# A change to a kernel

A Trainium2 kernel in raw Bass. Each change is traced through the code before it is run; then its result is given, and at the end why.

## The inputs

The reference program's inputs, by name, type and shape:

~~~text
L0_attn_x: float32 [16, 512, 128]
L0_attn_Wq: float32 [128, 128]
L0_attn_bq: float32 [128]
L0_attn_Wk: float32 [128, 128]
L0_attn_bk: float32 [128]
L0_attn_Wv: float32 [128, 128]
L0_attn_bv: float32 [128]
L0_attn_Wo: float32 [128, 128]
L0_attn_bo: float32 [128]
L0_ffn_gate_w: float32 [8, 128]
L0_ffn_w1: float32 [8, 512, 128]
L0_ffn_w2: float32 [8, 128, 512]
L0_ffn_w3: float32 [8, 512, 128]
~~~

## The kernel

This version passes the check below. Parts that the changes do not touch are left out, as marked.

~~~python
from contextlib import ExitStack
import numpy as np
import concourse.bass as bass
from concourse import mybir
P = 128
NB, L, D = 16, 512, 128
NH = 16
DK = D // NH
NT = NB * L
QC = L // P
HG = 4
NG = NH // HG
VW = 32
PARTS = 3
KR = PARTS * PARTS * DK
MR = 2
E, F = 8, 512
FC = F // P
HALVES = 2
TK = HALVES * P
REGION = NT + TK
FULL = 2 * NT // TK - (E - 1)
TILES = FULL + (2 * NT - FULL * TK) // P + E - 1
ROUTED = NB - 3
FIRST = 2 * ROUTED * L // TK - (E - 1)
ROW = 132
SKIP = 1 << 20
IDLE = 24
EPS = 1e-5
JITTER2 = 0.02
SCALE = float(1.0 / np.sqrt(np.float32(DK)))
BIG = 3.0e38
def layer(nc, xT, x, wqT, wkT, wvT, woT, bq, bk, bv, bo, gateT, w1T, w3T, w2T, out):
    f32, bf16, i32 = mybir.dt.float32, mybir.dt.bfloat16, mybir.dt.int32
    ALU, ACT, AXX = mybir.AluOpType, mybir.ActivationFunctionType, mybir.AxisListType.X
    parts_d = nc.dram_tensor("parts_d", [2, 2, PARTS, DK, NH * L], bf16).ap()
    y_d = nc.dram_tensor("y_d", [2 * NT, D], f32).ap()
    rows_d = nc.dram_tensor("rows_d", [E * REGION + E * TK, ROW], f32).ap()
# ... lines 39 to 42 left out
    with ctx:
        def sb(name, shape, dt=f32):
            return ctx.enter_context(nc.sbuf_tensor(name + "_sb", shape, dt))
        def sem(name):
            return ctx.enter_context(nc.semaphore(name))
        regions = [sb(f"region{n}", [P, E * F]) for n in range(4)]
        QS = [regions[n][:, :].bitcast(bf16).rearrange("p (h q) -> p h q", h=NH) for n in (0, 1)]
        KS = [regions[n][:, :].bitcast(bf16).rearrange("p (h q) -> p h q", h=NH) for n in (2, 3)]
        W1, W3, W2 = regions[0], regions[2], regions[1]
        pt_flat = [sb(f"probs{n}", [P, HG * QC * L]) for n in range(2)]
        PT = [t[:, :].rearrange("p (j c q) -> p j c q", j=HG, c=QC) for t in pt_flat]
# ... lines 54 to 69 left out
        VE = [sb(f"values{n}", [P, QC, NH, VW]) for n in range(2)]
# ... lines 71 to 75 left out
        TN = sb("TN", [P, NG, L // VW, VW])
# ... lines 77 to 85 left out
        LL = sb("logits", [P, 2, QC, E])
# ... lines 87 to 91 left out
        H = sb("H", [P, 2, QC, E])
# ... lines 93 to 104 left out
        XE = [sb(f"sent{n}", [P, QC, 2, ROW]) for n in range(2)]
# ... lines 106 to 108 left out
                                                for n in ("vareps", "negmean", "rstd", "shift"))
        f_stats = sb("final_stats", [P, 2, QC, 6])
        partition = sb("partition", [P, 1])
        tab = sb("tab", [1, 5, TILES])
        tabc = sb("tabc", [1, 7, E])
        padded = sb("padded", [1, 2, 2 * E])
        tabi, end_i = sb("tabi", [1, E], i32), sb("end_i", [1, E], i32)
        row0_i = sb("row0_i", [1, TILES], i32)
        woff_i = sb("woff_i", [1, TILES], i32)
        def psum(name, banks):
            return ctx.enter_context(nc.psum_tensor(name, [P, banks, L], f32))
        mx_ps = [psum(f"mx_ps{n}", 2) for n in range(2)]
        ring_ps = [psum(f"ring_ps{n}", 1) for n in range(3)]
        acc_ps = psum("acc_ps", 1)
        def carve(n, at, words):
            return pt_flat[n][:, at:at + words]
        RING, YRING = 6, 3
        values_flat = VE[0][:, :, :, :].rearrange("p c h v -> p (c h v)")
        XG = [values_flat[:, n * HALVES * ROW:(n + 1) * HALVES * ROW].rearrange("p (w r) -> p w r", w=HALVES)
              for n in range(RING)]
        parts_flat = [t[:, :, :].rearrange("p t q -> p (t q)").bitcast(f32) for t in qk_parts]
        XGT = [parts_flat[1][:, n * TK:(n + 1) * TK] for n in range(2)]
        at = 0
        SG = [carve(0, at + n * FC * TK, FC * TK).rearrange("p (c q) -> p c q", c=FC) for n in range(2)]
        at += 2 * FC * TK
        HH = [carve(0, at + n * FC * TK, FC * TK).rearrange("p (c q) -> p c q", c=FC) for n in range(2)]
        at += 2 * FC * TK
        YO = [carve(0, at + n * TK, TK).rearrange("p (w d) -> p w d", w=HALVES) for n in range(YRING)]
        W1T, W3T = ([t[:, :] for t in ts] for ts in (xT_sb, full))
        up_ps, lin_ps = (mx_ps[n][:, :, :].rearrange("p k (c q) -> p (k c) q", q=TK) for n in range(2))
        xgt_ps, y_ps = ring_ps[0][:, 0, :], ring_ps[1][:, 0, :]
        def tile_by_expert(first, last):
            words = (last - first) * E
            return [parts_flat[0][0:1, n * words:(n + 1) * words].rearrange("p (t e) -> p t e", e=E) for n in range(2)]
        FRING, RRING = 6, 4
        def carve3(n):
            return carve(1, n * L, L).rearrange("p (c d) -> p c d", c=QC)
        Y0, Y1 = ([carve3(FRING * k + n) for n in range(FRING)] for k in range(2))
        RES = [carve3(2 * FRING + n) for n in range(RRING)]
        sum_ps = [mx_ps[n // 2][:, n % 2, :] for n in range(4)]
        s_weights_qk, s_weights_qk_last = sem("weights_qk"), 16 * 2
        s_biases_qk = sem("biases_qk")
        s_weights, s_weights_last = sem("weights"), 16 * 8
        s_const, s_woh = sem("constants"), sem("halved_wo")
        s_pre, s_logits, s_mags = sem("gate_sum_step"), sem("logits_done"), sem("magnitudes_done")
        s_ones, s_const_dve = sem("rows_of_ones"), sem("constants_dve")
        s_pool_const, s_warm = sem("pool_constant"), sem("functions_loaded")
        s_xT, s_x = [sem(f"xT_loaded{n}") for n in range(2)], sem("x_loaded")
        s_split, s_split_step = sem("qk_split"), sem("qk_split_step")
        s_k0_split, s_k0_step = sem("first_k_split"), sem("first_k_split_step")
        s_parts_stored = [sem(f"{n}_parts_stored") for n in "qk"]
        s_qk_loaded, UNIT_LOADS = [sem(f"qk_loaded{n}") for n in range(2 * NG)], 16 * 2 * PARTS
        s_v_step = sem("values_without_key0")
        s_mx_ready, s_mx_done = sem("mx_ready"), sem("mx_done")
        s_m_split, s_m_split_step = sem("m_split"), sem("m_split_step")
        s_m_loaded = [sem(f"m_loaded{n}") for n in range(2)]
        s_ring_ready, s_ring_done = sem("ring_ready"), sem("ring_done")
        s_pv_ready, s_acc_drained = sem("pv_ready"), sem("acc_drained")
        s_norm, s_at = sem("norm_step"), sem("attn_transposed")
        s_xb, s_ysum = sem("x_plus_bo"), sem("residual_sum")
        s_ln, s_rstd = sem("ln_step"), sem("rstd_done")
# ... lines 170 to 173 left out
        s_w13, s_w2 = sem("expert_weights_in"), sem("expert_weights_out")
        s_xg = [sem(f"xg_loaded{n}") for n in range(RING)]
        s_xgt_ready, s_xgt = sem("xgt_ready"), sem("xgt_drained")
        s_up, s_lin, s_silu, s_h = sem("up_ready"), sem("lin_ready"), sem("silu_done"), sem("h_done")
        s_w_copied = sem("tile_weights_copied")
        s_y_ready, s_y = sem("y_ready"), sem("y_drained")
        s_y_out = [sem(f"y_scattered{n}") for n in range(YRING)]
        s_f_in = [sem(f"final_loaded{n}") for n in range(FRING)]
        s_f_step, s_f_rstd, s_f_sum = sem("final_step"), sem("final_rstd"), sem("final_sum")
# ... lines 183 to 185 left out
        UNITS, STEPS = NB * NG, 2 * QC
        PERIODS = range(-3 * NG, NB * NG)
        def is_unit(u):
            return 0 <= u < UNITS
        def is_seq(b):
            return 0 <= b < NB
        BEHIND = {(0, 5): ("px", -2), (1, 3): ("v0", 1), (1, 5): ("v1", 1), (2, 3): ("wo0", -1), (2, 5): ("wo1", -1),
                  (3, 1): ("q", 3), (3, 5): ("k", 3)}
        ONCE = {(-2 * NG, 0): ("gc", 0), (-2 * NG + 1, 0): ("gw", 0)}
        ROUTE = {(0, 1): 0, (0, 2): 1, (0, 3): 2, (0, 4): 3, (1, 1): 4, (1, 6): 5}
# ... lines 196 to 213 left out
        TAIL_RING = {(1, 1): ("px", NB - 2), (4, 0): ("wo0", NB - 1), (4, 1): ("wo1", NB - 1),
                     (15, 1): ("px", NB - 1)}
        TAIL = ring_count
# ... lines 217 to 219 left out
        def bank_of(n):
            return ring_ps[n % 3 if n < TAIL else 2][:, 0, :]
        def qk_loaded(u):
            return s_qk_loaded[u % (2 * NG)], UNIT_LOADS * (u // (2 * NG) + 1)
        def split_no(b, which):
            return 2 * b + which - (b > 0)
        def split_done(b, which):
            return (s_k0_split, 1) if (b, which) == (0, 1) else (s_split, split_no(b, which) + 1)
        def halves(t):
            return HALVES if t < FULL else 1
        def rows_in(t):
            return s_xg[t % RING], 16 * (t // RING + 1)
        def rows_out(t):
            return s_y_out[t % YRING], 16 * sum(halves(n) for n in range(t % YRING, t + 1, YRING))
        def is_tile(t):
            return 0 <= t < TILES
        SPARE, SENT = 16, 16 * 2 * QC
        NORM, LN, RT, SENT_STEPS, OFFS = 6, 2 * QC, 20, QC + 3, QC + 1
        block = ctx.enter_context(nc.Block())
        @block.sync
        def _(sp):
            def load_xT(b):
                if is_seq(b - 2):
                    sp.wait_ge(s_ring_ready, ring_at["v1", b - 2] + 1)
                sp.dma_start(xT_sb[b % 2][:, :], xT[:, b * L:(b + 1) * L]).then_inc(s_xT[b % 2], 16)
# ... lines 245 to 254 left out
            def load_x(b):
                if is_seq(b - 1):
                    sp.wait_ge(s_ysum, b)
                sp.dma_start(x_sb[:, :, :], x_b[b]).then_inc(s_x, 16)
            def store_parts(b, which):
                sp.wait_ge(*split_done(b, which))
                if is_seq(b - 2):
                    for g in range(NG):
                        sp.wait_ge(*qk_loaded(NG * (b - 2) + g))
                sp.dma_start(parts_d[b % 2, which].rearrange("t d (h q) -> (d h) t q", q=L),
                             qk_parts[which][:, :, :]).then_inc(s_parts_stored[which], 16)
# ... lines 266 to 284 left out
            def move_negmax(u):
                b, g = divmod(u, NG)
                sp.wait_ge(s_m_split, u + 1)
                for t in range(MR):
                    sp.dma_start(QS[b % 2][KR + t:KR + t + 1, HG * g:HG * (g + 1), :]
                                 .rearrange("o h (c q) -> o (h c) q", c=QC),
                                 negmax_parts[u % 2][:, t, :]).then_inc(s_m_loaded[u % 2], 16)
            def load_weights(u, s_loaded, *weights):
                sp.wait_ge(s_ring_ready, ring_at["st", u, 15] + 1)
                words = slice(E * F // NG * (u % NG), E * F // NG * (u % NG + 1))
                for dst, src in weights:
                    sp.dma_start(dst[:, words], src[:, words]).then_inc(s_loaded, 16)
# ... lines 297 to 317 left out
            def pad_ends():
                sp.wait_ge(s_ends, 1)
                for e in range(E):
                    end = sp.value_load(end_i[0:1, e:e + 1], min_val=0, max_val=E * REGION - TK)
                    sp.dma_start(rows_d[bass.ds(end, TK), :].rearrange("(w p) r -> p w r", w=HALVES),
                                 padrow[:, :].unsqueeze(1).to_broadcast([P, HALVES, ROW])).then_inc(s_pad, 16)
            load_x(NB - 1)
            sp.wait_ge(s_scattered, SPARE + SENT * ROUTED)
            sp.wait_ge(s_tab_done, 1)
            sp.wait_ge(s_pv_ready, UNITS - NG)
            for t in range(TILES):
                if t == RING:
# ... lines 330 to 336 left out
                if t >= RING:
                    sp.wait_ge(*rows_out(t - RING))
                row = sp.value_load(row0_i[0:1, t:t + 1], min_val=0, max_val=E * REGION + (E - 1) * TK)
                sp.dma_start(XG[t % RING][:, 0:halves(t), :], rows_d[bass.ds(row, P * halves(t)), :]
                             .rearrange("(w p) r -> p w r", p=P)).then_inc(s_xg[t % RING], 16)
            for t in range(TILES - YRING, TILES):
                sp.wait_ge(*rows_out(t))
            sp.wait_ge(s_pv_ready, UNITS)
            def final_load(b):
                if b >= FRING:
                    sp.wait_ge(s_f_sum, b - FRING + 1)
                for s, rows in enumerate((Y0, Y1)):
                    sp.dma_start(rows[b % FRING], y_f[s, b]).then_inc(s_f_in[b % FRING], 16)
            def final_store(b):
                sp.wait_ge(s_f_norm, b + 1)
                sp.dma_start(out_f[b], RES[b % RRING]).then_inc(s_f_stored[b % RRING], 16)
# ... lines 353 to 362 left out
        def _(pe):
            def ring_bank(*what):
                n = ring_at[what]
                if n >= 3:
                    pe.wait_ge(s_ring_done, n - 2 if n < TAIL else n)
                return bank_of(n)
# ... lines 369 to 381 left out
            def scores(u, i):
                b, g = divmod(u, NG)
                h, c = HG * g + i // QC, i % QC
                bank = ring_bank("st", u, i)
                if i == 0:
                    pe.wait_ge(s_m_loaded[u % 2], 16 * MR * (u // 2 + 1))
                nc.tensor.matmul(bank, KS[b % 2][0:KR + MR, h, P * c:P * (c + 1)],
                                 QS[b % 2][0:KR + MR, h, :], start=True, stop=True).then_inc(s_ring_ready, 1)
            def values(u, c):
                b, g = divmod(u, NG)
                if c == 0:
                    if u > 0:
                        pe.wait_ge(s_acc_drained, u)
                    pe.wait_ge(s_ring_done, ring_at["st", u, 15] + 1)
                    pe.wait_ge(s_v_step, 3 * (b + 1))
                for j in range(HG):
                    last = nc.tensor.matmul(acc_ps[VW * j:VW * (j + 1), 0, :], VE[b % 2][:, c, HG * g + j, :],
                                            PT[u % 2][:, j, c, :], start=(c == 0), stop=(c == QC - 1))
                if c == QC - 1:
                    last.then_inc(s_pv_ready, 1)
            def negmax_to_rows(u):
                bank = ring_bank("mT", u)
                pe.wait_ge(s_mx_done, STEPS * (u + 1))
                nc.tensor.transpose(bank[0:HG * QC, 0:P], rowmax[u % 2][:, :], ident[:, :])\
                  .then_inc(s_ring_ready, 1)
# ... lines 407 to 468 left out
            def tile_in(t):
                pe.wait_ge(*rows_in(t))
                for w in range(halves(t)):
                    last = nc.tensor.transpose(xgt_ps[:, TK * (t % 2) + P * w:TK * (t % 2) + P * (w + 1)],
                                               XG[t % RING][:, w, 0:P], ident[:, :])
                last.then_inc(s_xgt_ready, 1)
            def tile_up(t):
                pe.wait_ge(s_xgt, t + 1)
                pe.wait_ge(s_w_copied, 2 * t + 1)
                if t >= 1:
                    pe.wait_ge(s_silu, t)
                for c in range(FC):
                    n = P * halves(t)
                    last = nc.tensor.matmul(up_ps[:, c, 0:n], W1T[t % 2][:, P * c:P * (c + 1)], XGT[t % 2][:, 0:n],
                                            start=True, stop=True)
                last.then_inc(s_up, 1)
            def tile_lin(t):
                pe.wait_ge(s_w_copied, 2 * t + 2)
                if t >= 1:
                    pe.wait_ge(s_h, t)
                for c in range(FC):
                    n = P * halves(t)
                    last = nc.tensor.matmul(lin_ps[:, c, 0:n], W3T[t % 2][:, P * c:P * (c + 1)], XGT[t % 2][:, 0:n],
                                            start=True, stop=True)
                last.then_inc(s_lin, 1)
            def tile_down(t):
                if t == FIRST:
                    pe.wait_ge(s_tab_done, 3)
                expert = pe.value_load(woff_i[0:1, t:t + 1], min_val=0, max_val=(E - 1) * F)
                if t == 0:
                    pe.wait_ge(s_w2, 16 * NG)
                pe.wait_ge(s_h, t + 1)
                if t >= 2:
                    pe.wait_ge(s_y, t - 1)
                for w in range(halves(t)):
                    at = TK * (t % 2) + D * w
                    for c in range(FC):
                        last = nc.tensor.matmul(y_ps[:, at:at + D], HH[t % 2][:, c, P * w:P * (w + 1)],
                                                W2[:, bass.ds(expert + c * D, D)], start=(c == 0), stop=(c == FC - 1))
                last.then_inc(s_y_ready, 1)
            def beside(t, place):
                if t == 0:
                    for c in (0, 1) if place == 0 else (2, 3):
                        values(UNITS - 1, c)
                if (t, place) in TAIL_RING:
                    behind(*TAIL_RING[t, place])
            pe.wait_ge(s_tab_done, 1)
            pe.wait_ge(s_ring_done, TAIL)
            pe.wait_ge(s_mx_done, STEPS * UNITS)
            tile_in(0)
            for t in range(TILES + 1):
                if is_tile(t):
                    tile_up(t)
                beside(t, 0)
                if is_tile(t + 1):
                    tile_in(t + 1)
                if is_tile(t - 1):
                    tile_down(t - 1)
                if is_tile(t):
                    tile_lin(t)
                beside(t, 1)
            for n in range(IDLE):
                nc.tensor.matmul(acc_ps[:, 0, :], KS[1][:, 0, 0:P], KS[1][:, 0, :], start=True, stop=True)
            for b in range(NB):
                pe.wait_ge(s_f_in[b % FRING], 16 * 2 * (b // FRING + 1))
                if b >= 4:
                    pe.wait_ge(s_f_norm, b - 3)
                for n, part in enumerate((Y0, Y1)):
                    last = nc.tensor.matmul(sum_ps[b % 4], ident[:, :], part[b % FRING].rearrange("p c d -> p (c d)"),
                                            start=(n == 0), stop=(n == 1))
                last.then_inc(s_f_sum, 1)
        @block.scalar
        def _(act):
            for dst, src in ((bq_sb, bq), (bk_sb, bk)):
                nc.scalar.dma_start(dst[:, :], src).then_inc(s_biases_qk, 16)
            act.wait_ge(s_pool_const, 1)
            nc.scalar.activation(warm[:, :], ones[:, 0:1], ACT.Identity).then_inc(s_warm, 1)
            act.wait_ge(s_biases_qk, 16 * 2)
            def ring_bank(*what):
                act.wait_ge(s_ring_ready, ring_at[what] + 1)
                return bank_of(ring_at[what])
            def exp_chunk(u, i):
                if i == 0 and u >= 2:
                    act.wait_ge(s_pv_ready, u - 1)
                nc.scalar.activation(PT[u % 2][:, i // QC, i % QC, :], ring_bank("st", u, i),
                                     ACT.Exp, scale=SCALE).then_inc(s_ring_done, 1)
            def negmax_rows(u):
                if u >= 2:
                    act.wait_ge(s_m_split, u - 1)
                nc.scalar.activation(negmax[u % 2][:, :], ring_bank("mT", u)[0:HG * QC, 0:P], ACT.Copy)\
                  .then_inc(s_ring_done, 1)
            def behind(name, b):
                if name == "gc":
# ... lines 562 to 598 left out
            def load_first_queries(u):
                act.wait_ge(s_parts_stored[0], 16)
                act.wait_ge(s_ones, 1)
                for a in range(PARTS):
                    rows = slice(PARTS * DK * a, PARTS * DK * (a + 1))
                    nc.scalar.dma_start(QS[0][rows, HG * u:HG * (u + 1), :],
                                        parts_d[0, 0, a, :, HG * u * L:HG * (u + 1) * L].unsqueeze(1)
                                        .to_broadcast([DK, PARTS, HG * L])).then_inc(qk_loaded(u)[0], 16)
            def magnitudes(b):
                act.wait_ge(s_logits, b + 1)
                if b > 0:
                    act.wait_ge(s_rt, RT * b)
                nc.scalar.activation(mags[:, :, :], LL[:, 0, :, :], ACT.Abs).then_inc(s_mags, 1)
            def routing_exp(b):
                act.wait_ge(s_rt, RT * b + 8)
                nc.scalar.activation(expd[:, :, :, :], dist[:, :, :, :], ACT.Exp, scale=-1.0).then_inc(s_expd, 1)
# ... lines 615 to 638 left out
            def copy_weights(t):
                if t >= 2:
                    act.wait_ge(s_lin, t - 1)
                if t == FIRST:
                    act.wait_ge(s_tab_done, 3)
                expert = act.value_load(woff_i[0:1, t:t + 1], min_val=0, max_val=(E - 1) * F)
                for to, held in ((W1T, W1), (W3T, W3)):
                    nc.scalar.activation(to[t % 2], held[:, bass.ds(expert, F)], ACT.Copy, scale=2.0)\
                      .then_inc(s_w_copied, 1)
            def tile_in(t):
                act.wait_ge(s_xgt_ready, t + 1)
                n = P * halves(t)
                nc.scalar.activation(XGT[t % 2][:, 0:n], xgt_ps[:, TK * (t % 2):TK * (t % 2) + n], ACT.Copy)\
                  .then_inc(s_xgt, 1)
# ... lines 653 to 658 left out
            for t in range(TILES):
# ... lines 660 to 662 left out
                if t == 0:
                    act.wait_ge(s_pv_ready, UNITS - 1)
                n = P * halves(t)
                nc.scalar.activation(SG[t % 2][:, :, 0:n], up_ps[:, :, 0:n], ACT.Silu).then_inc(s_silu, 1)
# ... lines 667 to 684 left out
        def _(dve):
            V = nc.vector
            step_of = [0]
            def cst(ins):
                step_of[0] += 1
                ins.then_inc(s_const_dve, 1)
                dve.wait_ge(s_const_dve, step_of[0])
            two_ones = float(np.array([0x3F803F80], np.uint32).view(np.float32)[0])
            V.memset(regions[2][64:P, :], two_ones).then_inc(s_ones, 1)
            def clear(n):
                cst(V.memset(VE[n][:, :, :, :], 0.0))
                cst(V.memset(VE[n][:, :, :, 2 * DK], 1.0))
                cst(V.memset(VE[n][:, :, :, 2 * DK + 1], 1.0))
                cst(V.tensor_scalar(VE[n][:, 0, :, 2 * DK + 1], VE[n][:, 0, :, 2 * DK + 1], notkey0[:, 0:1],
                                    None, ALU.mult))
                cst(V.memset(XE[n][:, :, :, :], 0.0))
# ... lines 701 to 713 left out
            def maxima(u, k):
                n = STEPS * u + k
                if k == 0 and u >= 2:
                    dve.wait_ge(s_ring_ready, ring_at["mT", u - 2] + 1)
                dve.wait_ge(s_mx_ready, n + 1)
                V.tensor_reduce(rowmax[u % 2][:, 2 * k:2 * k + 2], mx_ps[n % 2][:, :, :], axis=AXX, op=ALU.max,
                                negate=True).then_inc(s_mx_done, 1)
            def sums_by_query(u):
                b, g = divmod(u, NG)
                if g == 0 and b > 0:
                    dve.wait_ge(s_norm, NORM * b)
                dve.wait_ge(s_pv_ready, u + 1)
                V.transpose(TN[:, g, :, :].rearrange("p c v -> p (c v)"), acc_ps[:, 0, :]).then_inc(s_acc_drained, 1)
            SUMS = TN[:, :, :, :].rearrange("p g c v -> p (g c) v")
            z, z2 = SUMS[:, :, 2 * DK], SUMS[:, :, 2 * DK + 1]
            r1, r2 = recips[:, 0, :], recips[:, 1, :]
            def reciprocals(b):
                dve.wait_ge(s_acc_drained, NG * (b + 1))
                V.scalar_tensor_tensor(out=r2, in0=z, scalar=1e-9, in1=z2, op0=ALU.mult, op1=ALU.max)\
                 .then_inc(s_norm, 1)
                V.reciprocal(r1, z).then_inc(s_norm, 1)
                dve.wait_ge(s_norm, NORM * b + 1)
                V.reciprocal(r2, r2).then_inc(s_norm, 1)
            def attn_to_rows(b):
                dve.wait_ge(s_norm, NORM * (b + 1))
                if b > 0:
                    dve.wait_ge(s_ring_ready, ring_at["wo1", b - 1] + 1)
                V.transpose(attnT[:, :], attn[:, :, :, :].rearrange("p c g d -> p (c g d)")).then_inc(s_at, 1)
            def ln_stats(b):
                dve.wait_ge(s_ysum, b + 1)
                for c in range(QC):
                    V.bn_stats(stats[:, c, :], ysum[:, c, :]).then_inc(s_ln, 1)
            def ln_moments(b):
                if b > 0:
                    dve.wait_ge(s_sent_step, SENT_STEPS * (b - 1) + QC)
                for c in range(QC):
                    dve.wait_ge(s_ln, LN * b + c + QC)
                    V.bn_aggr(meanvar[:, c, :], stats[:, c, :]).then_inc(s_ln, 1)
            H1, H2 = H[:, 0, :, :], H[:, 1, :, :]
            L1, L2 = LL[:, 0, :, :], LL[:, 1, :, :]
            def per_chunk(x):
                return x.unsqueeze(2).to_broadcast([P, QC, E])
            def per_choice(x):
                return x.unsqueeze(1).to_broadcast([P, 2, QC, E])
            def route(rb, part):
                par = rb % 2
                def rt(n):
                    dve.wait_ge(s_rt, RT * rb + n)
                def best(s, step):
                    V.tensor_reduce(top[:, s, :], LL[:, s, :, :], axis=AXX, op=ALU.max).then_inc(s_rt, 1)
                    rt(step + 1)
                    V.scalar_tensor_tensor(out=dist[:, s, :, :], in0=LL[:, s, :, :], scalar=-1.0,
                                           in1=per_chunk(top[:, s, :]), op0=ALU.mult, op1=ALU.add).then_inc(s_rt, 1)
                def first_of_best(s, step):
                    rt(step)
                    V.scalar_tensor_tensor(out=absl[:, :, :], in0=dist[:, s, :, :], scalar=0.0, in1=rev[:, :, :],
                                           op0=ALU.is_equal, op1=ALU.mult).then_inc(s_rt, 1)
                    rt(step + 1)
                    V.tensor_reduce(rank[:, :], absl[:, :, :], axis=AXX, op=ALU.max).then_inc(s_rt, 1)
# ... lines 773 to 776 left out
                elif part == 1:
# ... lines 778 to 780 left out
                    V.scalar_tensor_tensor(out=L2, in0=H1, scalar=-BIG, in1=L1,
                                           op0=ALU.mult, op1=ALU.add).then_inc(s_rt, 1)
                    rt(6)
                    best(1, 6)
                elif part == 2:
# ... lines 786 to 788 left out
                    rt(11)
                    V.tensor_tensor(Hs[:, :, :], H1, H2, ALU.add).then_inc(s_rt, 1)
                elif part == 3:
                    dve.wait_ge(s_mags, rb + 1)
# ... lines 793 to 795 left out
                    V.scalar_tensor_tensor(out=kept[:, :, :, :], in0=factor[:, :, :, :], scalar=JITTER2,
                                           in1=dist[:, :, :, :], op0=ALU.mult, op1=ALU.is_ge).then_inc(s_rt, 1)
                elif part == 4:
                    rt(14)
# ... lines 800 to 802 left out
                    rt(15)
                    V.tensor_reduce(wsum[:, :, :], factor[:, :, :, :], axis=AXX, op=ALU.add).then_inc(s_rt, 1)
                    rt(16)
                    if is_seq(rb - 2):
# ... lines 807 to 809 left out
                else:
                    dve.wait_ge(s_offs, OFFS * (rb + 1))
                    V.tensor_tensor(place[:, :, :], prefix[:, 0, :, :], offs[:, 0:QC, :], ALU.add).then_inc(s_rt, 1)
                    rt(18)
                    V.tensor_tensor(factor[:, :, :, :], H[:, :, :, :], per_choice(place[:, :, :]), ALU.mult)\
# ... lines 815 to 818 left out
            def tb(ins):
                step_of_tab[0] += 1
                ins.then_inc(s_tab, 1)
                dve.wait_ge(s_tab, step_of_tab[0])
            cnt, tiles, cum, taken, move, upto, start = (tabc[:, n, :] for n in range(7))
            tile_no, expert, row0, woff = (tab[:, n, :] for n in range(4))
            def whole_tiles(n, rows):
                tb(V.tensor_copy(tabi[:, :], n))
                tb(V.tensor_scalar(tabi[:, :], tabi[:, :], rows.bit_length() - 1, None, ALU.logical_shift_right))
                tb(V.tensor_copy(tiles, tabi[:, :]))
            def running_sum():
                of, into = padded[:, 0, :], padded[:, 1, :]
                tb(V.tensor_copy(of[:, E:2 * E], tiles))
                for shift in (1, 2):
                    tb(V.tensor_tensor(into[:, E:2 * E], of[:, E:2 * E], of[:, E - shift:2 * E - shift], ALU.add))
                    of, into = into, of
                tb(V.tensor_tensor(cum, of[:, E:2 * E], of[:, E - 4:2 * E - 4], ALU.add))
# ... lines 836 to 839 left out
                def by_tile(x):
                    return x.unsqueeze(1).to_broadcast([1, last - first, E])
# ... lines 842 to 849 left out
            def tile_rows(first, last, rows):
                which = slice(first, last)
                no = tab[:, 4, 0:last - first]
                tb(V.tensor_tensor(no, tile_no[:, 0:last - first], no, ALU.add))
                tb(V.tensor_tensor(no, no, start[:, 0:1].to_broadcast([1, last - first]), ALU.add))
                tb(V.tensor_scalar(row0[:, which], expert[:, which], float(REGION), None, ALU.mult))
                tb(V.scalar_tensor_tensor(out=row0[:, which], in0=no, scalar=float(rows), in1=row0[:, which],
                                          op0=ALU.mult, op1=ALU.add))
                tb(V.tensor_copy(row0_i[:, which], row0[:, which]))
                tb(V.tensor_scalar(woff[:, which], expert[:, which], float(E - 1), float(F), ALU.min, ALU.mult))
                V.tensor_copy(woff_i[:, which], woff[:, which]).then_inc(s_tab_done, 1)
            def take(n):
                tb(V.tensor_scalar(upto, cum, float(n), None, ALU.min))
                tb(V.tensor_tensor(upto[:, 1:E], upto[:, 1:E], cum[:, 0:E - 1], ALU.subtract))
                tb(V.tensor_scalar(upto, upto, 0.0, None, ALU.max))
                tb(V.tensor_tensor(taken, taken, upto, ALU.add))
            def first_tables():
                dve.wait_ge(s_parts_stored[0], 16 * NB)
                dve.wait_ge(s_offs, OFFS * ROUTED + 1)
                tb(V.memset(padded[:, :, :], 0.0))
                tb(V.memset(taken, 0.0))
                tb(V.memset(start, 0.0))
                tb(V.tensor_tensor(cnt, offs[0:1, 0, :], eoff[0:1, :], ALU.subtract))
                whole_tiles(cnt, TK)
                running_sum()
                tile_places(0, FIRST)
                tile_rows(0, FIRST, TK)
                take(FIRST)
            def full_by_expert():
                tb(V.tensor_tensor(cnt, offs[0:1, QC, :], eoff[0:1, :], ALU.subtract))
                whole_tiles(cnt, TK)
                tb(V.tensor_tensor(tiles, tiles, taken, ALU.subtract))
                tb(V.tensor_copy(start, taken))
                running_sum()
            def rest_by_expert():
                tb(V.tensor_scalar_add(cnt, cnt, float(P - 1)))
                whole_tiles(cnt, P)
                tb(V.tensor_scalar(start, taken, float(HALVES), None, ALU.mult))
                tb(V.tensor_tensor(tiles, tiles, start, ALU.subtract))
                running_sum()
# ... lines 890 to 910 left out
            def tail(t):
                if t == 0:
                    sums_by_query(UNITS - 2)
                    route(NB - 2, 0)
                    route(NB - 2, 1)
                elif t == 1:
                    sums_by_query(UNITS - 1)
                    reciprocals(NB - 1)
                    route(NB - 2, 2)
                    route(NB - 2, 3)
                elif t == 2:
                    route(NB - 2, 4)
                elif t == 3:
                    attn_to_rows(NB - 1)
                elif t == 4:
                    route(NB - 2, 5)
                elif t == 6:
                    ln_stats(NB - 1)
                    ln_moments(NB - 1)
                elif t in (12, 13):
                    route(NB - 1, 2 * (t - 12))
                    route(NB - 1, 2 * (t - 12) + 1)
                elif t == 15:
                    route(NB - 1, 4)
                elif t == 19:
                    route(NB - 1, 5)
                elif t == 20:
                    V.tensor_copy(end_i[:, :], offs[0:1, QC, :]).then_inc(s_ends, 1)
                elif t == 22:
                    full_by_expert()
                elif t == 24:
                    tile_places(FIRST, FULL)
                elif t == 26:
                    tile_rows(FIRST, FULL, TK)
                elif t == 28:
                    take(FULL - FIRST)
                elif t == 30:
                    rest_by_expert()
                elif t == 32:
                    tile_places(FULL, TILES)
                elif t == 34:
                    tile_rows(FULL, TILES, P)
            for t in range(TILES + 1):
                tail(t)
                if is_tile(t - 1):
                    dve.wait_ge(s_y_ready, t)
                    if t - 1 >= YRING:
                        dve.wait_ge(*rows_out(t - 1 - YRING))
                    for w in range(halves(t - 1)):
                        at = TK * ((t - 1) % 2) + D * w
                        row = XG[(t - 1) % RING][:, w, :]
                        last = V.scalar_tensor_tensor(out=YO[(t - 1) % YRING][:, w, :], in0=y_ps[:, at:at + D],
                                                      scalar=row[:, D + 1:D + 2], in1=row[:, 0:D],
                                                      op0=ALU.mult, op1=ALU.add)
                    last.then_inc(s_y, 1)
                if is_tile(t):
                    dve.wait_ge(s_silu, t + 1)
                    dve.wait_ge(s_lin, t + 1)
                    n = P * halves(t)
                    V.tensor_tensor(HH[t % 2][:, :, 0:n], lin_ps[:, :, 0:n], SG[t % 2][:, :, 0:n], ALU.mult)\
                     .then_inc(s_h, 1)
            for b in range(NB):
                dve.wait_ge(s_f_sum, b + 1)
                if b >= 2:
                    dve.wait_ge(s_f_step, 2 * QC * (b - 1))
                for c in range(QC):
                    V.bn_stats(f_stats[:, b % 2, c, :], sum_ps[b % 4][:, P * c:P * (c + 1)]).then_inc(s_f_step, 1)
                if b >= 2:
                    dve.wait_ge(s_f_rstd, 3 * (b - 1))
                for c in range(QC):
                    dve.wait_ge(s_f_step, 2 * QC * b + c + 1)
                    V.bn_aggr(f_meanvar[:, b % 2, c, :], f_stats[:, b % 2, c, :]).then_inc(s_f_step, 1)
                dve.wait_ge(s_f_step, 2 * QC * (b + 1))
                V.tensor_scalar(f_vareps[:, b % 2, :], f_meanvar[:, b % 2, :, 1], EPS, None, ALU.add)\
                 .then_inc(s_f_vareps, 1)
        @block.gpsimd
        def _(pool):
            G = nc.gpsimd
            step_of = [0]
            def cst(ins):
                step_of[0] += 1
                ins.then_inc(s_pool_const, 1)
                pool.wait_ge(s_pool_const, step_of[0])
            cst(G.memset(ones[:, :], 1.0))
            cst(G.affine_select(out=ident[:, :], in_=ones[:, :], compare_op=ALU.is_equal, fill=0.0, base=0,
                                pattern=[[-1, P]], channel_multiplier=1))
            cst(G.affine_select(out=upper[:, :], in_=ones[:, :], compare_op=ALU.is_gt, fill=0.0, base=0,
                                pattern=[[1, P]], channel_multiplier=-1))
            cst(G.tensor_scalar(centre[:, :], ident[:, :], -1.0 / D, 2.0, ALU.add, ALU.mult))
            cst(G.memset(minushalf[:, :], -0.5))
            cst(G.iota(rev[:, :, :], pattern=[[0, QC], [-1, E]], base=E, channel_multiplier=0,
                       allow_small_or_imprecise_dtypes=True))
            cst(G.iota(eoff[:, :], pattern=[[REGION // 64, E]], base=0, channel_multiplier=0,
                       allow_small_or_imprecise_dtypes=True))
            cst(G.tensor_scalar(eoff[:, :], eoff[:, :], 64.0, None, ALU.mult))
            cst(G.iota(partition[:, :], pattern=[[0, 1]], base=0, channel_multiplier=1,
                       allow_small_or_imprecise_dtypes=True))
            cst(G.tensor_scalar(notkey0[:, :], partition[:, :], 0.0, None, ALU.is_gt))
            cst(G.iota(dest[:, :, :], pattern=[[NT, 2], [P, QC]], base=0, channel_multiplier=1,
                       allow_small_or_imprecise_dtypes=True))
            cst(G.iota(tab[:, 0, :], pattern=[[1, TILES]], base=0, channel_multiplier=0,
                       allow_small_or_imprecise_dtypes=True))
            cst(G.memset(padrow[:, :], 0.0))
            cst(G.memset(padrow[:, D:D + 1].bitcast(i32), SKIP))
            G.memset(rank[:, :], 0.0).then_inc(s_const, 1)
            def split_negmax(u):
                pool.wait_ge(s_ring_done, ring_at["mT", u] + 1)
                if u >= 2:
                    pool.wait_ge(s_m_loaded[u % 2], 16 * MR * (u // 2))
                G.tensor_copy(negmax_parts[u % 2][:, 0, :], negmax[u % 2][:, :]).then_inc(s_m_split_step, 1)
                pool.wait_ge(s_m_split_step, u + 1)
                G.tensor_tensor(negmax_parts[u % 2][:, 1, :], negmax[u % 2][:, :], negmax_parts[u % 2][:, 0, :],
                                ALU.subtract).then_inc(s_m_split, 1)
# ... lines 1024 to 1036 left out
            def values_without_key0(b):
                VEb = VE[b % 2]
                pool.wait_ge(s_ring_done, ring_at["v1", b] + 1)
                if b == 0:
                    pool.wait_ge(s_weights, s_weights_last)
                G.tensor_tensor(VEb[:, :, :, 0:DK], VEb[:, :, :, DK:2 * DK],
                                bv_sb[:, :].rearrange("p (h d) -> p h d", h=NH).unsqueeze(1)
                                           .to_broadcast([P, QC, NH, DK]), ALU.add).then_inc(s_v_step, 1)
                pool.wait_ge(s_v_step, 3 * b + 1)
                G.tensor_scalar(VEb[:, 0, :, DK:2 * DK], VEb[:, 0, :, 0:DK], notkey0[:, 0:1], None,
                                ALU.mult).then_inc(s_v_step, 1)
                G.tensor_copy(VEb[:, 1:QC, :, DK:2 * DK], VEb[:, 1:QC, :, 0:DK]).then_inc(s_v_step, 1)
            def normalise(b):
                SUMS = TN[:, :, :, :].rearrange("p g c v -> p (g c) v")
                def by_head(t):
                    return t[:, :, :, :].rearrange("p g c d -> p (g c) d")
                def per_head(n):
                    return recips[:, n, :].unsqueeze(2).to_broadcast([P, NG * L // VW, DK])
                pool.wait_ge(s_norm, NORM * b + 3)
                G.tensor_tensor(by_head(T1), SUMS[:, :, 0:DK], per_head(0), ALU.mult).then_inc(s_norm, 1)
                G.tensor_tensor(by_head(T2), SUMS[:, :, DK:2 * DK], per_head(1), ALU.mult).then_inc(s_norm, 1)
                pool.wait_ge(s_norm, NORM * b + 5)
                if b > 0:
                    pool.wait_ge(s_at, b)
                G.tensor_tensor(attn[:, :, :, :].rearrange("p c g d -> p g c d"), T1[:, :, :, :], T2[:, :, :, :],
                                ALU.add).then_inc(s_norm, 1)
            def add_bo(b):
                pool.wait_ge(s_x, 16 * (b + 1))
                if b == 0:
                    pool.wait_ge(s_weights, s_weights_last)
                G.tensor_tensor(x_sb[:, :, :], x_sb[:, :, :],
                                bo_sb[:, :].unsqueeze(1).to_broadcast([P, QC, D]), ALU.add).then_inc(s_xb, 1)
            def residual(b):
                pool.wait_ge(s_ring_done, ring_at["wo1", b] + 1)
                if b > 0:
                    pool.wait_ge(s_logits, b)
                G.tensor_tensor(pregate[:, :, :], attn_out[:, :, D:D + E], xgate[b % 3][:, :, :], ALU.add)\
                 .then_inc(s_pre, 1)
                pool.wait_ge(s_xb, b + 1)
                if b > 0:
                    pool.wait_ge(s_sent_step, SENT_STEPS * b)
                G.tensor_tensor(ysum[:, :, :], attn_out[:, :, 0:D], x_sb[:, :, :], ALU.add).then_inc(s_ysum, 1)
            def inverse_deviation(b):
                pool.wait_ge(s_ln, LN * (b + 1))
                G.tensor_scalar(rstd[:, :], meanvar[:, :, 1], EPS, 4.0, ALU.add, ALU.mult).then_inc(s_rstd, 1)
                pool.wait_ge(s_rstd, 2 * b + 1)
                pool.wait_ge(s_pre, 2 * b + 1)
                G.tensor_tensor(pregate[:, :, :], pregate[:, :, :],
                                bog_sb[:, :].unsqueeze(1).to_broadcast([P, QC, E]), ALU.add).then_inc(s_pre, 1)
                G.tensor_tensor(rstd[:, :], rstd[:, :], minushalf[:, :], ALU.pow).then_inc(s_rstd, 1)
                pool.wait_ge(s_rstd, 2 * b + 2)
# ... lines 1088 to 1091 left out
                G.tensor_tensor(LL[:, 0, :, :], pregate[:, :, :],
                                rstd[:, :].unsqueeze(2).to_broadcast([P, QC, E]), ALU.mult).then_inc(s_logits, 1)
            def send_x(b):
                pool.wait_ge(s_rstd, 2 * (b + 1))
# ... lines 1096 to 1098 left out
                for c in range(QC):
                    G.tensor_scalar(first[:, c, :], ysum[:, c, :], meanvar[:, c, 0:1], rstd[:, c:c + 1],
                                    ALU.subtract, ALU.mult).then_inc(s_sent_step, 1)
                pool.wait_ge(s_sent_step, SENT_STEPS * b + QC)
                G.tensor_copy(second, first).then_inc(s_sent_step, 1)
                G.tensor_copy(XE[b % 2][:, :, :, D].bitcast(i32).rearrange("p c s -> p s c"), dest[:, :, :])\
                 .then_inc(s_sent_step, 1)
                pool.wait_ge(s_sent_step, SENT_STEPS * b + QC + 2)
                G.tensor_scalar(dest[:, :, :], dest[:, :, :], float(L), None, ALU.add).then_inc(s_sent_step, 1)
            def count_rows(b):
                pool.wait_ge(s_ring_done, ring_at["px", b] + 1)
                if b > 0:
                    pool.wait_ge(s_rt, RT * (b - 1) + 18)
                if b == ROUTED + 1:
                    pool.wait_ge(s_tab_done, 1)
                if b > 0:
                    pool.wait_ge(s_offs, OFFS * b)
                G.tensor_copy(offs[:, 0, :], offs[:, QC, :] if b > 0 else eoff[:, :]).then_inc(s_offs, 1)
                for c in range(QC):
                    pool.wait_ge(s_offs, OFFS * b + 1 + c)
                    G.tensor_tensor(offs[:, c + 1, :], offs[:, c, :], prefix[:, 1, c, :], ALU.add).then_inc(s_offs, 1)
            def scatter(b, s, chunks=range(QC)):
                pool.wait_ge(s_rt, RT * (b + 1))
                pool.wait_ge(s_sent_step, SENT_STEPS * (b + 1))
                for c in chunks:
                    G.indirect_dma_start(rows_d, bass.IndirectOffsetOnAxis(ap=pos[b % 2][:, s, c:c + 1], axis=0),
                                         XE[b % 2][:, c, s, :], None).then_inc(s_scattered, 16)
# ... lines 1126 to 1163 left out
            def tail(t):
                b = NB - 1
                if t == 0:
                    add_bo(b)
                elif t == 1:
                    normalise(b)
                elif t == 2:
                    count_rows(b - 1)
                elif t == 5:
                    residual(b)
                elif t in (6, 9):
                    scatter(b - 1, (t - 6) // 3)
                elif t == 7:
                    inverse_deviation(b)
                elif t == 11:
                    send_x(b)
                elif t == 17:
                    count_rows(b)
                elif t in (20, 21, 22, 23):
                    scatter(b, (t - 20) // 2, range(t % 2 * 2, t % 2 * 2 + 2))
            for t in range(TILES):
                tail(t)
                pool.wait_ge(s_y, t + 1)
                for w in range(halves(t)):
                    G.indirect_dma_start(y_d, bass.IndirectOffsetOnAxis(
                        ap=XG[t % RING][:, w, D:D + 1].bitcast(i32), axis=0), YO[t % YRING][:, w, :], None,
                        bounds_check=2 * NT - 1, oob_is_err=False).then_inc(s_y_out[t % YRING], 16)
            for b in range(NB):
                n = b % 2
                pool.wait_ge(s_f_step, 2 * QC * (b + 1))
                if b >= 2:
                    pool.wait_ge(s_f_norm, b - 1)
                G.tensor_scalar(f_negmean[:, n, :], f_meanvar[:, n, :, 0], -1.0, None, ALU.mult).then_inc(s_f_rstd, 1)
                pool.wait_ge(s_f_vareps, b + 1)
                G.tensor_tensor(f_rstd[:, n, :], f_vareps[:, n, :], minushalf[:, :], ALU.pow).then_inc(s_f_rstd, 1)
                pool.wait_ge(s_f_rstd, 3 * b + 2)
                G.tensor_tensor(f_shift[:, n, :], f_negmean[:, n, :], f_rstd[:, n, :], ALU.mult).then_inc(s_f_rstd, 1)
_SHAPES = {
    "xT": (D, NT), "x": (NT, D), "wqT": (D, D), "wkT": (D, D), "wvT": (D, D), "woT": (D, D),
# ... lines 1203 to 1205 left out
def kernel(**inputs):
# ... lines 1207 to 1210 left out
    def by_element(t):
        return t.reshape(NH, DK, -1).swapaxes(0, 1).reshape(t.shape)
# ... lines 1213 to 1225 left out
    args = [nc.dram_tensor(k, list(_SHAPES[k]), mybir.dt.float32, kind="ExternalInput").ap() for k in _SHAPES]
    out = nc.dram_tensor("out", [NT, D], mybir.dt.float32, kind="ExternalOutput").ap()
# ... lines 1228 to 1231 left out
~~~

## The check

Each version is built for the chip and then run in the instruction-level simulator with its race detector on. The run must end, and the outputs must be finite and agree with the reference within bounds. A version can fail by a data race, a semaphore race, a deadlock, NaN or inf, wrong values, a read of memory that it has not written, or a refusal by the build. The simulator fills memory that was never written with NaN and refuses most reads of bytes that still belong to an earlier tile.

## Change 1, to the kernel above

~~~diff
--- before.py
+++ after.py
@@ -136,7 +136,7 @@
         YO = [carve(0, at + n * TK, TK).rearrange("p (w d) -> p w d", w=HALVES) for n in range(YRING)]
         W1T, W3T = ([t[:, :] for t in ts] for ts in (xT_sb, full))
         up_ps, lin_ps = (mx_ps[n][:, :, :].rearrange("p k (c q) -> p (k c) q", q=TK) for n in range(2))
-        xgt_ps, y_ps = ring_ps[0][:, 0, :], ring_ps[1][:, 0, :]
+        xgt_ps, y_ps = ring_ps[0][:, 0, :], [ring_ps[1][:, 0, :], acc_ps[:, 0, :]]
         def tile_by_expert(first, last):
             words = (last - first) * E
             return [parts_flat[0][0:1, n * words:(n + 1) * words].rearrange("p (t e) -> p t e", e=E) for n in range(2)]
@@ -498,12 +498,13 @@
                 if t == 0:
                     pe.wait_ge(s_w2, 16 * NG)
                 pe.wait_ge(s_h, t + 1)
+                if t == 1:
+                    pe.wait_ge(s_acc_drained, UNITS)
                 if t >= 2:
                     pe.wait_ge(s_y, t - 1)
                 for w in range(halves(t)):
-                    at = TK * (t % 2) + D * w
                     for c in range(FC):
-                        last = nc.tensor.matmul(y_ps[:, at:at + D], HH[t % 2][:, c, P * w:P * (w + 1)],
+                        last = nc.tensor.matmul(y_ps[t % 2][:, D * w:D * (w + 1)], HH[t % 2][:, c, P * w:P * (w + 1)],
                                                 W2[:, bass.ds(expert + c * D, D)], start=(c == 0), stop=(c == FC - 1))
                 last.then_inc(s_y_ready, 1)
             def beside(t, place):
@@ -522,10 +523,10 @@
                 beside(t, 0)
                 if is_tile(t + 1):
                     tile_in(t + 1)
+                if is_tile(t):
+                    tile_lin(t)
                 if is_tile(t - 1):
                     tile_down(t - 1)
-                if is_tile(t):
-                    tile_lin(t)
                 beside(t, 1)
             for n in range(IDLE):
                 nc.tensor.matmul(acc_ps[:, 0, :], KS[1][:, 0, 0:P], KS[1][:, 0, :], start=True, stop=True)
@@ -952,23 +953,22 @@
                     tile_rows(FULL, TILES, P)
             for t in range(TILES + 1):
                 tail(t)
-                if is_tile(t - 1):
-                    dve.wait_ge(s_y_ready, t)
-                    if t - 1 >= YRING:
-                        dve.wait_ge(*rows_out(t - 1 - YRING))
-                    for w in range(halves(t - 1)):
-                        at = TK * ((t - 1) % 2) + D * w
-                        row = XG[(t - 1) % RING][:, w, :]
-                        last = V.scalar_tensor_tensor(out=YO[(t - 1) % YRING][:, w, :], in0=y_ps[:, at:at + D],
-                                                      scalar=row[:, D + 1:D + 2], in1=row[:, 0:D],
-                                                      op0=ALU.mult, op1=ALU.add)
-                    last.then_inc(s_y, 1)
                 if is_tile(t):
                     dve.wait_ge(s_silu, t + 1)
                     dve.wait_ge(s_lin, t + 1)
                     n = P * halves(t)
                     V.tensor_tensor(HH[t % 2][:, :, 0:n], lin_ps[:, :, 0:n], SG[t % 2][:, :, 0:n], ALU.mult)\
                      .then_inc(s_h, 1)
+                if is_tile(t - 1):
+                    dve.wait_ge(s_y_ready, t)
+                    if t - 1 >= YRING:
+                        dve.wait_ge(*rows_out(t - 1 - YRING))
+                    for w in range(halves(t - 1)):
+                        row = XG[(t - 1) % RING][:, w, :]
+                        last = V.scalar_tensor_tensor(out=YO[(t - 1) % YRING][:, w, :], in0=y_ps[(t - 1) % 2][:, D * w:D * (w + 1)],
+                                                      scalar=row[:, D + 1:D + 2], in1=row[:, 0:D],
+                                                      op0=ALU.mult, op1=ALU.add)
+                    last.then_inc(s_y, 1)
             for b in range(NB):
                 dve.wait_ge(s_f_sum, b + 1)
                 if b >= 2:
~~~

### Trace

1. The diff, in order.
 - `y_ps` becomes a list: `ring_ps[1][:, 0, :]` for even tiles and `acc_ps[:, 0, :]` for odd ones.
 - `tile_down` gains `pe.wait_ge(s_acc_drained, UNITS)` at t == 1. Its output moves from column `TK * (t % 2) + D * w` to `y_ps[t % 2][:, D * w:D * (w + 1)]`.
 - The PE loop now runs `tile_lin(t)` before `tile_down(t - 1)`.
 - The vector loop now forms HH for tile t (`s_h`) before draining y for t-1 (`s_y`), and reads the new bank.

2. Constants: FULL = 16384/256 - 7 = 57, and TILES = 57 + (16384 - 14592)/128 + 7 = 78. UNITS = 64. The tiles are 0 to 77, so the last is odd and has one half.

3. Operands. Two halves use columns 0:256 of a 512-column bank. Output is fp32 from the PE, and the vector read has one PSUM tensor input. The pointer scalar and `in1` come from XG in SBUF. These are legal.

4. Does `tile_down(1)` overwrite attention sums still in `acc_ps`? `values(63, c)` runs in `beside(0, 0)` and `beside(0, 1)`. The vector engine's `tail(1)` calls `sums_by_query(63)`, whose transpose raises `s_acc_drained` to 64. `tile_down(1)` runs at PE trip 2 and waits for 64. This end of the bank's reuse is closed.

5. Can the new orders deadlock? First trips: lin(0), then HH(0); PE trip 1 does up(1), in(2), lin(1) with `s_h` >= 1, and down(0) with `s_h` >= 1. Vector trip 1 does `tail(1)`, which needs `s_pv_ready` 64 from PE trip 0, then HH(1) after lin(1), then y(0) after down(0). Middle trip t = 40: lin(40) needs HH(39) from vector trip 39. down(39) needs `s_y` >= 38, which y(37) gives in vector trip 38. HH(40) needs lin(40), and y(39) then needs `s_y_ready` 40 from down(39). No cycle appears in the printed lines. The left-out `behind` bodies are not judged.

6. Does HH(t) overwrite an operand that down(t-2) still reads? HH[t % 2] is written in vector trip t. Trip t-1 has already waited `s_y_ready` >= t-1, the completion of down(t-2). Closed. XGT and `lin_ps` keep their protection: in(t+1) still follows lin(t-1) on the PE, and lin(t) waits `s_h` >= t.

7. Can down(t) write the bank from which y(t-1) is read? The old vector order put y(t-1) before HH(t), so `s_h` >= t+1 also covered that read; now it does not. At t = 40, down(40) writes `ring_ps[1]` while y(39) reads `acc_ps`, which are different banks. The same bank was last read by y(38), and `s_y` >= 39 covers it. The split does its work within the loop.

8. Who else touches `acc_ps` after the loop? The unchanged lines are `for n in range(IDLE): nc.tensor.matmul(acc_ps[:, 0, :], KS[1][:, 0, 0:P], KS[1][:, 0, :], start=True, stop=True)`, 24 of them, each covering all 512 columns.
 Last trip, t = 78: `tile_up`, `tile_in` and `tile_lin` are skipped, and `tile_down(77)` writes `acc_ps` columns 0:128, raising `s_y_ready` to 78. `beside(78, 1)` does nothing, as TAIL_RING has no key 78. The IDLE matmuls follow with no wait.
 On the vector engine, trip 78 waits `s_y_ready` >= 78 and then reads `y_ps[1][:, 0:128]`, the same bank and columns.

9. Is there any earlier wait that covers this read? The last PE waits in `tile_down(77)` are `s_h` >= 78 and `s_y` >= 76, which reach y(75). y(77) raises `s_y` to 78, and no PE wait asks for that before IDLE. Indeed y(77) can start only once down(77) completes, just as the first IDLE matmul is free to proceed. The Trainium skill's PSUM page says a PE write and a VectorE read of one bank and quadrant at the same time raise a collision, and calls for semaphore guarding per bank. PE queue order covers only down(77) against IDLE. In the old code IDLE wrote `acc_ps` when, on the vector engine, only `sums_by_query` had used it.

10. Forecast: the reorder itself is sound, but the final tile's drain from `acc_ps` is unordered with the IDLE matmuls on every schedule. Wrong values for tile 77 could follow from the overwrite, but the race detector meets the unordered write and read first. A data race in PSUM is expected.

Verdict before the run: it fails with a data race (chance of passing: 3 in 100).

### Result

The version failed with a data race.

~~~text
PsumBankConflict: PSUM bank conflict (core 0): DVE READ(acc_ps) and the earlier PE WRITE(acc_ps) both use PSUM bank 7, partitions 0-31, and nothing orders them: the earlier instruction is PE instruction #4684 and engine DVE is only synchronized with PE instructions through #4664.
Prior Instruction I-12236 :  PE Matmult out=[dt.float32@acc_ps_set:[[512, 128], [1, 512]]] in=[dt.bfloat16@region3_sb_set:[[8192, 128], [1, 512]], dt.bfloat16@region3_sb_set:[[8192, 128], [1, 128]]] start_tensor_calc=True stop_tensor_calc=True tile_size=(128, 128) tile_position=(0, 0) 
Current Instruction I-19894 : DVE TensorScalarPtr wait:S[y_scattered2]>=704 out=[dt.float32@probs0_sb_set+4608:[[8192, 128], [1, 128]]] in=[dt.float32@acc_ps_set:[[512, 128], [1, 128]], dt.float32@values0_sb_set+1449:[[2048, 128], [1, 1]], dt.float32@values0_sb_set+1320:[[2048, 128], [1, 128]]] op0=AluOpType.mult reverse0=False op1=AluOpType.add reverse1=False apply_transpose=False is_tensor_scalar_addr=False is_scalar_tensor_tensor=True is_tensor_tensor_scan=False negate_second_output=False  update:S[y_drained]++1
~~~

## Trying a fix

Steps 8 and 9 found it. PE #4684 writes `acc_ps`, bank 7, from `region3` over 512 columns: an IDLE matmul. DVE, synchronized through #4664, drains tile 77, its 704 being `rows_out(74)`. IDLE needs a wait for `s_y` at TILES.

~~~diff
--- before.py
+++ after.py
@@ -529,4 +529,5 @@
                     tile_down(t - 1)
                 beside(t, 1)
+            pe.wait_ge(s_y, TILES)
             for n in range(IDLE):
                 nc.tensor.matmul(acc_ps[:, 0, :], KS[1][:, 0, 0:P], KS[1][:, 0, :], start=True, stop=True)
~~~

`s_y` reaches 78 only when the drain of tile 77 has read `acc_ps`, so every IDLE matmul is ordered after it. That drain needs `s_y_ready` 78 from `tile_down(77)`, already issued, and scatters that do not depend on IDLE, so no cycle arises. IDLE uses no other result bank. The remaining risk is a second fault in the reordered loop or the left-out bodies, which the first would have hidden only if it came later; that risk is small. Chance of passing: 93 in 100.

The patched version passed the check.

The run confirms that `pe.wait_ge(s_y, TILES)` removes the reported conflict and adds no deadlock in the simulator; the patched version was not run on a chip. It cures the fault, and the reordered loop and both y banks stay. It gives up the overlap of the idle matmuls with the last drain. By the printed lines, `ring_ps[0]` as the idle output would also do, since `tile_up(77)` already waits for its last read; that version was not run.

## Why change 1 failed

The deciding rule is from the Trainium skill's PSUM page: a TensorE write beside a VectorE read in one bank and quadrant raises `PSUM_COLLISION` and can spoil the read, so a chip is exposed too; idle results may also overwrite y before it is read. Before the change the last vector read of `acc_ps` was `sums_by_query(UNITS - 1)` in `tail(1)`, ahead of HH(1), and the `s_h` waits of `tile_down` ordered it before IDLE.

The trace in hindsight. The forecast was right, by the real cause, and steps 8 and 9 decided it. The split that step 7 credits within the loop says nothing of a writer after the loop, and the last tile is odd, so its y lies in the bank that the idle matmuls use.

The pass of the patched version bears out, for the simulator, steps 4 to 7 on the new order and the reuse of `acc_ps`. It also answers the doubt that step 5 left open about the bodies of `behind`: no deadlock arose with them in place.

To carry over. When a PSUM bank is given a new user, list every other user of that bank, throwaway matmuls after the loop included, and check that its accesses are ordered against those the new user makes from another engine, before its first trip and after the read of its last.
